# A change to a kernel

A Trainium2 kernel in raw Bass. Each change is traced through the code before it is run; then its result is given, and at the end why.

## The inputs

From the reference program:

~~~python
kernel_name = 'mk_recurrent_d1_jaxref_r8_88a42d'
~~~

The reference program's inputs, by name, type and shape:

~~~text
L0_attn_hidden_states: float32 [8, 512, 256]
L0_attn_Wq: float32 [256, 32, 64]
L0_attn_bq: float32 [32, 64]
L0_attn_Wk: float32 [256, 8, 64]
L0_attn_bk: float32 [8, 64]
L0_attn_Wv: float32 [256, 8, 64]
L0_attn_bv: float32 [8, 64]
L0_attn_Wo: float32 [32, 64, 256]
L0_attn_bo: float32 [256]
L0_attn_sinks: float32 [32]
L0_ffn_weight: float32 [256, 256]
L0_ffn_weight_scale: float32 []
L0_ffn_bias: float32 [256]
~~~

## The kernel

This version passes the check below. Parts that the changes do not touch are left out, as marked.

~~~python
from contextlib import ExitStack
import numpy as np
import concourse.bass as bass
import concourse.mybir as mybir
F32 = mybir.dt.float32
F32R = mybir.dt.float32r
BF16 = mybir.dt.bfloat16
U32 = mybir.dt.uint32
ALU = mybir.AluOpType
ACT = mybir.ActivationFunctionType
AX = mybir.AxisListType
P = 128
BATCH, SEQ, M = 8, 512, 256
HEADS, KV, D = 32, 8, 64
GROUP = HEADS // KV
TILES = SEQ // P
KT = M // P
HALF = D // 2
# ... lines 19 to 21 left out
NR = 2 * GROUP
DV = D + 1
V_SLOTS = KV + 1
W_K, W_V, W_Q = 0, QUADS * 2 * P, QUADS * 2 * P + KV * D
# ... lines 26 to 28 left out
SCALE = D ** -0.25
# ... lines 30 to 44 left out
BLOCKS = [[k for k in (t - 1, t + 1, t) if 0 <= k < TILES] for t in range(TILES)]
FIRST = [sum(len(b) for b in BLOCKS[:t]) for t in range(TILES + 1)]
CUT = [sum(len(b) - 1 for b in BLOCKS[:t]) for t in range(TILES + 1)]
NB, NCUT = FIRST[-1], CUT[-1]
def upto(eng, sem, count):
    if count > 0:
        eng.wait_ge(sem, count)
def stand_apart(eng, passed):
    eng.sem_inc(passed, 1)
def back(step, q, n):
    return (step, q - n) if q >= n else (step - 1, q - n + TILES)
def real(step):
    return 0 <= step < STEPS
# ... lines 58 to 76 left out
def gated_window_attention(nc, x, w_all, b_q, b_k, b_v, w_o, b_o, sinks, w_ffn, w_scale, b_ffn, rope_cos, rope_sin,
# ... lines 78 to 80 left out
    with ExitStack() as ctx:
        def sb(name, shape, dt):
            return ctx.enter_context(nc.sbuf_tensor(name, shape, dt))
# ... lines 84 to 91 left out
        v_bias = sb("v_bias", [P, KV * D], F32)
# ... lines 93 to 119 left out
        scale_row = sb("scale_row", [1, 4], F32)
        inv_scale = sb("inv_scale", [P, 1], F32)
        q_even = sb("q_even", [P, SEQ], F32)
        q_odd = sb("q_odd", [P, SEQ], F32)
        q_first = sb("q_first", [P, SEQ], F32)
        q_second = sb("q_second", [P, SEQ], F32)
        q_first_hi = sb("q_first_hi", [P, SEQ], F32)
        q_second_hi = sb("q_second_hi", [P, SEQ], F32)
        k_first = sb("k_first", [P, SEQ], F32)
        k_second = sb("k_second", [P, SEQ], F32)
        k_first_hi = sb("k_first_hi", [P, SEQ], F32)
        k_second_hi = sb("k_second_hi", [P, SEQ], F32)
        qT_full = sb("qT_full", [P, 2, GROUP, SEQ], F32R)
        qT_high = sb("qT_high", [P, 2, GROUP, SEQ], F32R)
        kT_high = sb("kT_high", [P, 3, SEQ], F32R)
# ... lines 135 to 141 stand in the diff
        sink_arg = sb("sink_arg", [P, 2, 2, GROUP], F32)
        sink_exp = sb("sink_exp", [P, 2, TILES, GROUP], F32)
        stage = sb("stage", [P, 2 * CHUNK], F32)
        prob = stage[:, 0:NP * GROUP * P].rearrange("p (s n) -> p s n", s=NP)
        den = sb("den", [P, GROUP], F32)
        rden = sb("rden", [P, GROUP], F32)
        o_norm = sb("o_norm", [P, GROUP, D], F32)
        oT_hi = sb("oT_hi", [P, 2, KT * P], F32R)
        oT_lo = sb("oT_lo", [P, 2, KT * P], F32R)
        def bank(name):
            return ctx.enter_context(nc.psum_tensor(name, [P, 512], F32))
        ring = [bank(f"ring{i}") for i in range(3)]
        score = [bank(f"score{i}") for i in range(2)]
        pv_bank = bank("pv_bank")
        acc = [bank(f"acc{i}") for i in range(2)]
        pv = pv_bank[:, 0:GROUP * DV].rearrange("p (h d) -> p h d", h=GROUP)
        def sem(name):
            return ctx.enter_context(nc.semaphore(name))
# ... lines 160 to 166 stand in the diff
        s_w_scaled = sem("w_scaled")
        s_x_got = sem("x_got")
        s_x_odd_got = sem("x_odd_got")
        s_x_even_got = sem("x_even_got")
        s_res_got = sem("res_got")
        s_out_put = sem("out_put")
        s_ln_bn = sem("ln_bn")
        s_ln_stat = sem("ln_stat")
        s_ln_eps = sem("ln_eps")
        s_ln_rstd = sem("ln_rstd")
        s_xn_done = sem("xn_done")
        s_ln_done = sem("ln_done")
        s_amax_done = sem("amax_done")
        s_amax_pe = sem("amax_pe")
        s_amax_self = sem("amax_self")
# ... lines 182 to 222 left out
        s_max_rows_done = sem("max_rows_done")
# ... lines 224 to 226 left out
        s_mh_done = sem("mh_done")
# ... lines 228 to 232 left out
        s_pv_pe = sem("pv_pe")
        s_norm_self = sem("norm_self")
        s_norm_done = sem("norm_done")
# ... lines 236 to 263 left out
        def _(sp):
            def load_x(m):
                if m >= 3:
                    sp.wait_ge(s_ln_done, m - 1)
                buf, got, _ = first_x(m)
                sp.dma_start(buf[:, :, :], x_t[m]).then_inc(got, 16)
            def load_chunk(n):
                if n >= 2:
                    sp.wait_ge(s_w_lo_done, n - 1)
                sp.dma_start(staged(n), chunks[n][0]).then_inc(stage_in[n % 2], 16)
            def keys_in(t):
                quad, r = t // QUAD, slice(t % QUAD, P, QUAD)
                sp.wait_ge(s_k_lo, 2 * quad + 2)
                upto(sp, s_score_pe, NB * (t - 2))
                upto(sp, s_kT_in, K_IN * t)
                for row, part in ((0, k_first_hi), (HALF, k_second_hi), (D, k_first_hi), (D + HALF, k_second_hi)):
                    sp.dma_start(kT_high[row:row + HALF, t % 3, :].bitcast(F32), part[r, :]).then_inc(s_kT_in, 16)
                for row, part in ((0, k_first), (HALF, k_second)):
                    sp.dma_start(kT_low[row:row + HALF, t % 3, :].bitcast(F32), part[r, :]).then_inc(s_kT_in, 16)
            def queries_in(a):
                parts = ((0, q_first, q_first_hi, s_first_lo, s_qT_first_in),
                         (HALF, q_second, q_second_hi, s_second_lo, s_qT_second_in))
                upto(sp, s_score_pe, NB * (a - 1))
                for row, low, high, ready, done in parts:
                    sp.wait_ge(ready, a + 1)
                    upto(sp, done, Q_IN * a)
                    sp.dma_start(qT_full[row:row + HALF, a % 2, :, :].bitcast(F32), low[:, :]).then_inc(done, 16)
                    sp.dma_start(qT_full[D + row:D + row + HALF, a % 2, :, :].bitcast(F32), high[:, :]) \
                        .then_inc(done, 16)
            def highs_in(b):
                sp.wait_ge(s_qT_first_in, Q_IN * (b + 1))
                sp.wait_ge(s_qT_second_in, Q_IN * (b + 1))
# ... lines 296 to 305 stand in the diff
            def step(it):
                n, k = it // KV, it % KV
                t, a, b = it + 2, it + 2, it + 1
                if real(b):
# ... lines 310 to 323 stand in the diff
                    keys_in(t)
                if k == 0 and n >= 1:
                    result(n - 1, 1)
                if it == 0:
                    sp.wait_ge(s_xq_done, 2)
                    sp.dma_start(x_in[:, :, :], x_t[1]).then_inc(s_x_got, 16)
                if k == 2 and 0 <= n < BATCH:
                    if n == 0:
                        sp.wait_ge(s_ln_done, BATCH)
                    else:
                        sp.wait_ge(s_out_put, 32 * n)
                    sp.dma_start(x_res[:, :, :], x_t[n]).then_inc(s_res_got, 16)
                if k == KV - 1 and 0 <= n < BATCH - 2:
                    sp.wait_ge(s_xq_done, 2 * n + 4)
                    sp.dma_start(x_in[:, :, :], x_t[n + 2]).then_inc(s_x_got, 16)
# ... lines 339 to 341 left out
            for dst, src in consts:
                sp.dma_start(dst, src).then_inc(s_const_in, 16)
# ... lines 344 to 346 left out
            load_chunk(3)
            for m in range(3, BATCH):
                load_x(m)
                if m + 1 < N_CHUNKS:
                    load_chunk(m + 1)
                if m == 5:
                    step(-2)
            for it in range(-1, STEPS + 1):
                step(it)
            sp.wait_ge(s_out_put, 32 * BATCH)
        @block.gpsimd
        def _(pool):
            nc.gpsimd.memset(ident[:, :], 0.0).then_inc(s_id_memset, 1)
            nc.gpsimd.memset(mask[:, :], 0.0).then_inc(s_id_memset, 1)
            nc.gpsimd.memset(eps[:, :], LN_EPS).then_inc(s_id_memset, 1)
# ... lines 362 to 370 stand in the diff
                                    base=0, pattern=[[-1, P]], channel_multiplier=1).then_inc(s_id_ready, 1)
            def rstd_of(i):
                pool.wait_ge(s_ln_stat, i + 1)
                nc.gpsimd.tensor_tensor(var_eps[:, :], moments[:, :, 1], eps[:, :], ALU.add).then_inc(s_ln_eps, 1)
                pool.wait_ge(s_ln_eps, i + 1)
                nc.gpsimd.tensor_tensor(rstd[:, :], var_eps[:, :], minus_half[:, :], ALU.pow).then_inc(s_ln_rstd, 1)
            def turn_even(a):
                pool.wait_ge(s_even_done, a + 1)
                upto(pool, s_qT_first_in, Q_IN * a)
                upto(pool, s_qT_second_in, Q_IN * a)
                nc.gpsimd.tensor_tensor(q_first[:, :], q_even[:, :], cos[:, :], ALU.mult).then_inc(s_rope, 1)
                nc.gpsimd.tensor_tensor(q_second[:, :], q_even[:, :], sin[:, :], ALU.mult).then_inc(s_rope, 1)
            def turn_odd(a):
                pool.wait_ge(s_odd_done, a + 1)
                nc.gpsimd.tensor_tensor(q_second_hi[:, :], q_odd[:, :], sin[:, :], ALU.mult).then_inc(s_rope, 1)
# ... lines 386 to 388 left out
            def turn_rest(a):
                nc.gpsimd.tensor_tensor(q_odd[:, :], q_odd[:, :], cos[:, :], ALU.mult).then_inc(s_rope, 1)
                pool.wait_ge(s_rope, 6 * a + 5)
                nc.gpsimd.tensor_tensor(q_second[:, :], q_second[:, :], q_odd[:, :], ALU.add).then_inc(s_rope, 1)
# ... lines 393 to 400 left out
            def keys_sum(quad):
# ... lines 402 to 404 left out
                nc.gpsimd.tensor_tensor(k_second[:, :], k_second[:, :], k_second_hi[:, :], ALU.add) \
# ... lines 406 to 412 left out
            def finish(n, j):
                pool.wait_ge(s_gated, n * 2 + j + 1)
                pool.wait_ge(s_res_got, 16 * n + 16)
                nc.gpsimd.tensor_tensor(x_res[:, 2 * j:2 * j + 2, :], x_res[:, 2 * j:2 * j + 2, :],
                                        gate[:, 2 * j:2 * j + 2, :], ALU.add).then_inc(s_fin_done, 1)
            def cut(c, q):
                for n, k in enumerate(BLOCKS[q]):
# ... lines 420 to 423 left out
                    pr = prob[:, q % 2 * 3 + n, :].rearrange("p (h n) -> p h n", h=GROUP)
                    stand_apart(pool, s_pool_passed)
                    nc.gpsimd.affine_select(out=pr, in_=pr, compare_op=ALU.is_ge, fill=0.0, base=0,
                                            pattern=[[0, GROUP], [sign, P]], channel_multiplier=-sign) \
# ... lines 428 to 451 left out
                        keys_low(quad)
                    if q == 3 and real(a):
                        second_low(a)
                    if k == 0 and n >= 1 and q in (1, 3):
                        finish(n - 1, q // 2)
            rstd_of(0)
            rstd_of(1)
            for it in range(-2, STEPS + 1):
                step(it)
        @block.scalar
        def _(act):
            def chunk_high(n):
                act.wait_ge(stage_in[n % 2], 16 * (n // 2 + 1))
                if n == FFN_CHUNK:
                    act.wait_ge(s_const_in, 16 * len(consts))
# ... lines 467 to 473 stand in the diff
                act.wait_ge(s_xT_pe, m * KT + k + 1)
                nc.scalar.activation(xT_hi[:, k, :], ring[2 - k][:, :], ACT.Copy).then_inc(s_xT_hi_done, 1)
            def xq_turned(m, k):
                act.wait_ge(s_xqT_pe, m * KT + k + 1)
                nc.scalar.activation(xqT[:, k, :], ring[2 - k][:, :], ACT.Copy).then_inc(s_xqT_done, 1)
            def scale_x(m):
                act.wait_ge(s_inv_ready, 1)
                act.wait_ge(s_xn_done, m + BATCH if m else 1)
                act.wait_ge(s_xT_pe, m * KT + KT)
                nc.scalar.activation(x_in[:, :, :], x_in[:, :, :], ACT.Copy, scale=inv_scale[:, 0:1]) \
                    .then_inc(s_x_scaled, 1)
            def ffn_exp(n, j):
                act.wait_ge(s_ffn_clamped, n * 2 + j + 1)
                nc.scalar.activation(ffn_e[:, :, :], ffn_e[:, :, :], ACT.Exp, scale=-1.0) \
                    .then_inc(s_ffn_exp, 1)
            def exps(c, q, n):
                act.wait_ge(s_score_pe, NB * c + FIRST[q] + n + 1)
                nc.scalar.activation(prob[:, q % 2 * 3 + n, :], score[(FIRST[q] + n) % 2][:, :], ACT.Exp) \
                    .then_inc(s_exp_done, 1)
            def even_out(a):
                act.wait_ge(s_q_pe, 2 * a + 1)
                upto(act, s_rope, 6 * (a - 1) + 2)
                nc.scalar.activation(q_even[:, :], ring[1][:, :], ACT.Identity,
                                     bias=q_bias[:, a % KV * 2:a % KV * 2 + 1]).then_inc(s_even_done, 1)
            def odd_out(a):
                act.wait_ge(s_q_pe, 2 * a + 2)
                upto(act, s_rope, 6 * a)
                nc.scalar.activation(q_odd[:, :], ring[1][:, :], ACT.Identity,
                                     bias=q_bias[:, a % KV * 2 + 1:a % KV * 2 + 2]).then_inc(s_odd_done, 1)
            def first_high(a):
                act.wait_ge(s_rope, 6 * a + 4)
                nc.scalar.activation(q_first_hi[:, :].bitcast(F32R), q_first[:, :], ACT.Copy).then_inc(s_first_hi, 1)
            def second_high(a):
                act.wait_ge(s_rope, 6 * a + 6)
                nc.scalar.activation(q_second_hi[:, :].bitcast(F32R), q_second[:, :], ACT.Copy) \
                    .then_inc(s_second_hi, 1)
            def keys_high(quad):
                act.wait_ge(s_k_summed, 2 * quad + 2)
                nc.scalar.activation(k_first_hi[:, :].bitcast(F32R), k_first[:, :], ACT.Copy).then_inc(s_k_hi, 1)
# ... lines 513 to 526 stand in the diff
                quad = 2 * n + 1 + k // 4
                for q in range(TILES):
                    fill = (it + 2) * TILES + q
                    other = chunk_at(n, k, q)
                    if it == 0 and q == 0:
                        scale_x(0)
                        act.wait_ge(s_w_lo_done, N_CHUNKS)
                    if q == 0 and real(a):
                        even_out(a)
                    if real(it):
                        exps(it, q, 0)
# ... lines 538 to 543 stand in the diff
                        x_high(other[1], 0)
                        x_high(other[1], 1)
                    if other is not None and other[0] == "xq":
                        xq_turned(n, 0)
# ... lines 548 to 557 stand in the diff
                        first_high(a)
                    if (k, q) in ((2, 0), (6, 2)) and quad < BATCH * QUADS:
                        keys_high(quad)
                    if it < 0 and fill + FIRST_CHUNKS < N_CHUNKS:
                        chunk_high(fill + FIRST_CHUNKS)
                    if (k, q) in ((2, 0), (4, 0)) and 0 <= n < BATCH:
# ... lines 564 to 569 stand in the diff
                x_high(0, k)
            for it in range(-2, STEPS + 1):
                step(it)
        @block.vector
        def _(dve):
            def statistics(buf, tiles):
                for t in tiles:
                    nc.vector.bn_stats(stats[:, t, :], buf[:, t, :]).then_inc(s_ln_bn, 1)
            def moments_of(i):
                upto(dve, s_xn_done, i)
                for t in range(TILES):
                    dve.wait_ge(s_ln_bn, TILES * i + t + 1)
                    stand_apart(dve, s_dve_passed)
                    last = nc.vector.bn_aggr(moments[:, t, :], stats[:, t, :])
                last.then_inc(s_ln_stat, 1)
            def normalise(i, buf, tiles):
                dve.wait_ge(s_ln_rstd, i + 1)
                for t in tiles:
                    last = nc.vector.tensor_scalar(buf[:, t, :], buf[:, t, :], moments[:, t, 0:1], rstd[:, t:t + 1],
                                                   ALU.subtract, ALU.mult)
                if TILES - 1 in tiles:
                    last.then_inc(s_xn_done, 1)
# ... lines 592 to 610 left out
            def quantise(m, j):
                val, big = x_in[:, 2 * j:2 * j + 2, :], ffn_e[:, :, :]
                dve.wait_ge(s_quant_self, 6 * m + 3 * j + 2)
                nc.vector.tensor_tensor(val, val, big, ALU.add).then_inc(s_quant_self, 1)
                dve.wait_ge(s_quant_self, 6 * m + 3 * j + 3)
                upto(dve, s_xqT_pe, KT * m)
                nc.vector.tensor_tensor(xq[:, 2 * j:2 * j + 2, :], val, big, ALU.subtract).then_inc(s_xq_done, 1)
            def x_low(m, k):
                dve.wait_ge(s_xT_hi_done, KT * m + k + 1)
                nc.vector.tensor_tensor(xT_lo[:, k, :], ring[2 - k][:, :], xT_hi[:, k, :].bitcast(F32),
                                        ALU.subtract).then_inc(s_xT_lo_done, 1)
            def ffn_bias_on(n, j):
                upto(dve, s_fin_done, (n - 1) * 2 + j + 1)
                dve.wait_ge(s_ffn_pe, n * 2 + j + 1)
                nc.vector.tensor_tensor(gate[:, 2 * j:2 * j + 2, :],
                                        ring[2][:, :].rearrange("p (t m) -> p t m", t=2),
                                        ffn_bias[:, :].rearrange("p (a m) -> p a m", a=1)
                                        .broadcast_to([P, 2, M]), ALU.add).then_inc(s_ffn_z, 1)
            def ffn_clamp(n, j):
                dve.wait_ge(s_ffn_z, n * 2 + 2)
                dve.wait_ge(s_xq_done, n * 2 + 2)
                upto(dve, s_gate_done, n * 2 + j)
                nc.vector.tensor_scalar(ffn_e[:, :, :], gate[:, 2 * j:2 * j + 2, :], SIGMOID_LOWEST, None,
                                        ALU.max).then_inc(s_ffn_clamped, 1)
            def ffn_one_more(n, j):
                dve.wait_ge(s_ffn_exp, n * 2 + j + 1)
                nc.vector.tensor_scalar(ffn_e[:, :, :], ffn_e[:, :, :], 1.0, None, ALU.add).then_inc(s_ffn_sum, 1)
# ... lines 638 to 642 left out
            def ffn_gate(n, j):
                dve.wait_ge(s_ffn_inverse, n * 8 + j * 4 + 4)
                pair = gate[:, 2 * j:2 * j + 2, :]
                nc.vector.tensor_tensor(pair, pair, ffn_e[:, :, :], ALU.mult).then_inc(s_gate_done, 1)
            def gated(n, j):
# ... lines 648 to 650 left out
                pair = gate[:, 2 * j:2 * j + 2, :]
                sums = ffn_e[:, :, :]
                nc.vector.tensor_tensor(sums, acc[j][:, :].rearrange("p (t m) -> p t m", t=2),
                                        out_bias[:, :].rearrange("p (a m) -> p a m", a=1).broadcast_to([P, 2, M]),
                                        ALU.add).then_inc(s_fin_read, 1)
                dve.wait_ge(s_fin_read, n * 2 + j + 1)
                nc.vector.tensor_tensor(pair, sums, pair, ALU.mult).then_inc(s_gated, 1)
            def keys_turn(quad, odd):
                dve.wait_ge(s_k_pe, 2 * quad + odd + 1)
                b = k_bias[:, quad % QUADS * 2 + odd:quad % QUADS * 2 + odd + 1]
                if odd:
                    parts = ((k_first_hi, sin), (k_second_hi, cos))
                else:
                    upto(dve, s_kT_in, K_IN * QUAD * quad)
                    parts = ((k_first, cos), (k_second, sin))
                for dst, turn in parts:
                    nc.vector.scalar_tensor_tensor(dst[:, :], ring[1][:, :], b, turn[:, :], ALU.add, ALU.mult) \
                        .then_inc(s_k_turned, 1)
            def values(m, t):
                dve.wait_ge(s_v_pe, TILES * m + t + 1)
                last = KV - 1 + m % 2
                nc.vector.tensor_tensor(v[:, 0:KV - 1, t, 0:D],
                                        ring[1][:, 0:(KV - 1) * D].rearrange("p (g d) -> p g d", d=D),
                                        v_bias[:, 0:(KV - 1) * D].rearrange("p (g d) -> p g d", d=D), ALU.add)
                nc.vector.tensor_tensor(v[:, last, t, 0:D], ring[1][:, (KV - 1) * D:], v_bias[:, (KV - 1) * D:],
                                        ALU.add).then_inc(s_v_done, 1)
            def maximum(b, q, h):
                dve.wait_ge(s_max_pe, TILES * GROUP * b + GROUP * q + heads_of(q).index(h) + 1)
                if q % 2 == 0 and h == 0:
                    upto(dve, s_neg_done, 2 * b + q // 2 - 2 + 1)
                k0, cols = window(q)
                m0 = (k0 - q + 1) * P
                stand_apart(dve, s_dve_passed)
                nc.vector.tensor_tensor_reduce(junk[:, h % 2, 0:cols], ring[h % 2][:, 0:cols], mask[:, m0:m0 + cols],
                                               1.0, LOWEST, ALU.add, ALU.max,
                                               row_max[:, q // 2, q % 2, h:h + 1]).then_inc(s_max_done, 1)
            def negated(s, pair):
                g, i = s % KV, 2 * s + pair
                dve.wait_ge(s_max_done, TILES * GROUP * s + 2 * GROUP * (pair + 1))
                upto(dve, s_sink_done, i - 1)
                n_s = neg_sink[:, g * GROUP:(g + 1) * GROUP].rearrange("p (a h) -> p a h", a=1) \
                    .broadcast_to([P, 2, GROUP])
# ... lines 693 to 715 stand in the diff
                dve.wait_ge(s_oT_hi_done, TILES * c + q + 1)
                nc.vector.tensor_tensor(oT_lo[:, q % 2, :], ring[2][:, 0:KT * P], oT_hi[:, q % 2, :].bitcast(F32),
                                        ALU.subtract).then_inc(s_oT_lo_done, 1)
            def largest():
                dve.wait_ge(s_ln_done, BATCH)
                nc.vector.tensor_reduce(amax[:, :], absmax[:, :], AX.X, ALU.max).then_inc(s_amax_done, 1)
                dve.wait_ge(s_amax_pe, 1)
                nc.vector.tensor_reduce(scale_row[:, 0:1], ring[2][0:1, 0:P], AX.X, ALU.max).then_inc(s_amax_self, 1)
                dve.wait_ge(s_amax_self, 1)
                nc.vector.tensor_scalar(scale_row[:, 1:2], scale_row[:, 0:1], 1.0 / FP8_MAX, SCALE_EPS, ALU.mult,
                                        ALU.max).then_inc(s_amax_self, 1)
                dve.wait_ge(s_amax_self, 2)
                nc.vector.reciprocal(scale_row[:, 2:3], scale_row[:, 1:2]).then_inc(s_amax_self, 1)
                dve.wait_ge(s_scale_pe, 1)
                nc.vector.tensor_copy(inv_scale[:, :], ring[2][:, 0:1]).then_inc(s_inv_ready, 1)
            def beside(it, n, k, q):
                m = n + 1
                fill = (it + 2) * TILES + q
                if it < 0:
                    if fill + 2 < BATCH:
                        buf, got, count = first_x(fill + 2)
                        dve.wait_ge(got, count)
                        statistics(buf, range(TILES))
                        moments_of(fill + 2)
                    if 3 <= fill + 2 <= BATCH:
                        measure(fill + 1)
                    if fill == BATCH - 1:
                        largest()
# ... lines 744 to 763 left out
                    elif slot == 2:
                        ffn_one_more(n, j)
                    elif 3 <= slot <= 6:
                        ffn_invert(n, j, slot - 3)
                    elif slot == 7:
                        ffn_gate(n, j)
                if k >= 6 and m < BATCH:
                    if (k, q) in ((6, 2), (7, 0)):
                        exponents(m, k - 6)
                    elif (k, q) in ((6, 3), (7, 1)):
                        quantise(m, k - 6)
            def step(it):
                n, k = it // KV, it % KV
                b = it + 1
                for q in range(TILES):
# ... lines 779 to 784 stand in the diff
                        if other[0] == "k":
                            keys_turn(other[1], other[2])
                        elif other[0] == "v":
                            values(other[1], other[2])
                        elif other[0] == "x":
                            x_low(other[1], 0)
# ... lines 791 to 808 stand in the diff
                        chunk_low(fill + FIRST_CHUNKS)
            nc.vector.memset(kT_low[D:D + 32, :, :].bitcast(F32), 1.0).then_inc(s_ones_ready, 1)
            dve.wait_ge(s_x_got, 16)
            statistics(x_in, range(TILES))
            moments_of(0)
            normalise(0, x_in, range(TILES))
            measure(0)
            chunk_low(0)
            x_low(0, 0)
            x_low(0, 1)
            chunk_low(1)
            dve.wait_ge(s_const_in, 16 * len(consts))
            nc.vector.tensor_scalar(neg_sink[:, :], neg_sink[:, :], -1.0, None, ALU.mult).then_inc(s_sink_negated, 1)
            dve.wait_ge(s_x_odd_got, 16)
            statistics(gate, range(TILES))
# ... lines 824 to 832 left out
        def _(pe):
            def turn_x(m, k):
                for t in range(TILES):
                    last = nc.tensor.transpose(ring[2 - k][:, t * P:(t + 1) * P], x_in[:, t, k * P:(k + 1) * P],
                                               ident[:, :])
                last.then_inc(s_xT_pe, 1)
            def turn_xq(m, k):
                for t in range(TILES):
                    last = nc.tensor.matmul(ring[2 - k][:, t * P:(t + 1) * P], xq[:, t, k * P:(k + 1) * P],
                                            ident_b[:, :], start=True, stop=True)
                last.then_inc(s_xqT_pe, 1)
            def ffn(n, j):
                pe.wait_ge(s_xqT_done, n * KT + KT)
                for t in range(2):
                    tile = 2 * j + t
                    for k in range(KT):
                        for part in (ffn_hi, ffn_lo):
                            last = nc.tensor.matmul(ring[2][:, t * M:(t + 1) * M], xqT[:, k, tile * P:(tile + 1) * P],
                                                    part[:, k * M:(k + 1) * M], start=(k == 0 and part is ffn_hi),
                                                    stop=(k == KT - 1 and part is ffn_lo))
                last.then_inc(s_ffn_pe, 1)
            def project(col, done):
                products = [(w, xs, k) for k in range(KT)
                            for w, xs in ((w_hi, xT_hi), (w_lo, xT_hi), (w_hi, xT_lo))]
                for n, (w, xs, k) in enumerate(products):
                    last = nc.tensor.matmul(ring[1][:, :], w[:, k, col:col + P], xs[:, k, :], start=(n == 0),
                                            stop=(n == len(products) - 1))
                last.then_inc(done, 1)
            def project_values(t):
                products = [(xs, w, k) for k in range(KT)
                            for xs, w in ((xT_hi, w_hi), (xT_hi, w_lo), (xT_lo, w_hi))]
                for n, (xs, w, k) in enumerate(products):
                    last = nc.tensor.matmul(ring[1][:, :], xs[:, k, t * P:(t + 1) * P], w[:, k, W_V:W_V + KV * D],
                                            start=(n == 0), stop=(n == len(products) - 1))
                last.then_inc(s_v_pe, 1)
            def queries(a, odd):
                if odd:
                    pe.wait_ge(s_even_done, a + 1)
                else:
                    upto(pe, s_max_done, TILES * GROUP * (a - 1) - GROUP)
# ... lines 873 to 879 left out
            def turn_max(s, pair):
                pe.wait_ge(s_neg_done, 2 * s + pair + 1)
                upto(pe, s_max_rows_done, 2 * s + pair)
                for t in range(2):
                    last = nc.tensor.matmul(ring[2][0:NR, t * P:(t + 1) * P], neg_parts[:, pair, t, :], ident_r[:, :],
                                            start=True, stop=True)
                last.then_inc(s_max_turned_pe, 1)
            def score_rows(b, q, h, it, slot):
# ... lines 888 to 897 left out
                done = TILES * GROUP * b + GROUP * q
                if h < 2:
                    upto(pe, s_max_done, done - (0 if h == 1 else 1 if q == 0 else 2))
                else:
                    pe.wait_ge(s_max_done, done + heads_of(q).index(h - 2) + 1)
                k0, cols = window(q)
                nc.tensor.matmul(ring[h % 2][:, 0:cols], qT_full[:, b % 2, h, q * P:(q + 1) * P],
                                 kT_high[:, b % 3, k0 * P:k0 * P + cols], start=True, stop=True).then_inc(s_max_pe, 1)
            def ring1_read(other):
                kind, i, j = other
                if kind == "k":
                    pe.wait_ge(s_k_turned, 4 * i + 2 * j + 2)
                elif kind == "v":
                    pe.wait_ge(s_v_done, TILES * i + j + 1)
                elif kind == "x":
                    pe.wait_ge(s_xT_lo_done, KT * i + KT)
                else:
                    pe.wait_ge(s_xqT_done, KT * i + KT)
            def scores(c, q, n):
                k, blk = BLOCKS[q][n], FIRST[q] + n
# ... lines 918 to 929 stand in the diff
                    if c % KV == 0:
# ... lines 931 to 937 stand in the diff
                                            v[:, slot, k, :], start=(n == 0), stop=(n == len(BLOCKS[q]) - 1))
                if h == GROUP - 1:
                    last.then_inc(s_pv_pe, 1)
            def turn_o(c, q):
                pe.wait_ge(s_norm_done, TILES * c + q + 1)
                upto(pe, s_oT_lo_done, TILES * c + q)
                o_flat = o_norm[:, :, :].rearrange("p h d -> p (h d)")
                for k in range(KT):
                    last = nc.tensor.transpose(ring[2][:, k * P:(k + 1) * P], o_flat[:, k * P:(k + 1) * P],
                                               ident[:, :])
                last.then_inc(s_oT_pe, 1)
            def out_project(c, q):
                fresh = c % KV == 0 and q % 2 == 0
                if fresh:
                    upto(pe, s_fin_read, (c // KV - 1) * 2 + q // 2 + 1)
                pe.wait_ge(s_oT_lo_done, TILES * c + q + 1)
                for k in range(KT):
                    for left, right in ((oT_hi, wo_hi), (oT_hi, wo_lo), (oT_lo, wo_hi)):
                        col = (c % KV * KT + k) * M
                        last = nc.tensor.matmul(acc[q // 2][:, (q % 2) * M:(q % 2 + 1) * M],
# ... lines 958 to 960 left out
                last.then_inc(s_wo_pe, 1)
            def largest():
                pe.wait_ge(s_amax_done, 1)
                pe.wait_ge(s_max_rows_done, 1)
                nc.tensor.transpose(ring[2][0:1, 0:P], amax[:, :], ident[:, :]).then_inc(s_amax_pe, 1)
                pe.wait_ge(s_amax_self, 3)
                nc.tensor.matmul(ring[2][:, 0:1], ones[:, :], scale_row[:, 2:3], start=True, stop=True) \
                    .then_inc(s_scale_pe, 1)
            def other_chunk(other, b, q):
                kind, i, j = other
                upto(pe, s_max_done, TILES * GROUP * b + GROUP * q)
# ... lines 972 to 983 left out
            def step(it):
                n, k = it // KV, it % KV
                b = it + 1
                for q in range(TILES):
                    other = chunk_at(n, k, q)
                    c1, c2, c3 = back(it, q, 1), back(it, q, 2), back(it, q, 3)
                    r, tile = back(it + 1, q, 1)
                    def ring2_free():
                        if real(c3[0]):
                            pe.wait_ge(s_oT_lo_done, TILES * c3[0] + c3[1] + 1)
                        elif it == 0 and q == 2:
                            pe.wait_ge(s_max_rows_done, 2)
                    def row(h):
                        if real(r):
                            score_rows(r, tile, h, it, q)
                    def weighed(h):
                        if real(c1[0]):
                            weigh(*c1, h)
                    def maxima_turn():
                        if q == 1 and real(it):
                            ring2_free()
                            if it == 0:
                                pe.wait_ge(s_inv_ready, 1)
                            turn_max(it, 1)
                        if q == 3 and real(b):
                            ring2_free()
                            turn_max(b, 0)
                    def heads_turn():
                        if real(c2[0]):
                            if q == 1 and real(it):
                                pe.wait_ge(s_max_rows_done, 2 * it + 2)
                            if q == 3 and real(b):
                                pe.wait_ge(s_max_rows_done, 2 * b + 1)
# ... lines 1017 to 1035 left out
                                turn_x(other[1], 0)
                            if other[0] == "xq":
                                pe.wait_ge(s_xq_done, 2 * n + 2)
                                ring2_free()
                                turn_xq(n, 0)
                            other_chunk(other, r, tile)
                        if (k, q) in ((1, 0), (1, 2)) and 0 <= n < BATCH:
                            ring2_free()
                            ffn(n, q // 2)
                    if q == 0:
                        weighed(0)
                        extra()
                        row(0)
                        weighed(1)
                        row(1)
                        weighed(2)
# ... lines 1052 to 1078 stand in the diff
            turn_x(0, 1)
            pe.wait_ge(s_xT_lo_done, KT)
            pe.wait_ge(s_w_lo_done, FIRST_CHUNKS)
            project(W_K, s_k_pe)
            pe.wait_ge(s_k_turned, 2)
            project(W_K + P, s_k_pe)
            for it in range(-2, STEPS + 1):
                step(it)
def kernel(L0_attn_hidden_states, L0_attn_Wq, L0_attn_bq, L0_attn_Wk, L0_attn_bk, L0_attn_Wv, L0_attn_bv, L0_attn_Wo,
           L0_attn_bo, L0_attn_sinks, L0_ffn_weight, L0_ffn_weight_scale, L0_ffn_bias):
    import concourse.bacc as bacc
    from concourse.bass_utils import run_bass_kernel_spmd
    def host(a):
        return np.asarray(a)
    wq = host(L0_attn_Wq).reshape(KT, P, KV, GROUP, HALF, 2).transpose(0, 1, 2, 5, 4, 3).reshape(KT, P, KV * 2 * P)
    wk = host(L0_attn_Wk).reshape(KT, P, QUADS, QUAD, HALF, 2).transpose(0, 1, 2, 5, 4, 3) \
        .reshape(KT, P, QUADS * 2 * P)
    wv = host(L0_attn_Wv).reshape(KT, P, KV * D)
    w_all = np.concatenate([wk, wv, wq], axis=2)
    b_q = host(L0_attn_bq).reshape(KV, GROUP, HALF, 2).transpose(2, 1, 0, 3).reshape(P, KV * 2)
# ... lines 1099 to 1101 left out
    inv_freq = np.float32(1.0) / np.float32(WAVELENGTH) ** (np.arange(D // 2, dtype=np.float32) * np.float32(2.0) / D)
# ... lines 1103 to 1105 left out
    arrays = {"x": host(L0_attn_hidden_states), "w_all": w_all, "b_q": b_q, "b_k": b_k,
              "b_v": host(L0_attn_bv).reshape(KV * D), "w_o": w_o, "b_o": host(L0_attn_bo),
# ... lines 1108 to 1117 left out
~~~

## The check

Each version is built for the chip and then run in the instruction-level simulator with its race detector on. The run must end, and the outputs must be finite and agree with the reference within bounds. A version can fail by a data race, a semaphore race, a deadlock, NaN or inf, wrong values, a read of memory that it has not written, or a refusal by the build. The simulator fills memory that was never written with NaN and refuses most reads of bytes that still belong to an earlier tile.

## Change 1, to the kernel above

~~~diff
--- before.py
+++ after.py
@@ -135,7 +135,8 @@
         kT_low = sb("kT_low", [P, 3, SEQ], F32R)
         v = sb("v", [P, V_SLOTS, TILES, DV], F32)
         neg_parts = sb("neg_parts", [P, 2, 2, NR], F32R)
-        turned_rows = sb("turned_rows", [NR, 2 * P], F32)
+        own_rows = sb("own_rows", [NR, GROUP], F32)
+        o_raw = sb("o_raw", [P, 2, GROUP * DV], F32)
         junk = sb("junk", [P, 2, 3 * P], BF16)
         row_max = sb("row_max", [P, 2, 2, GROUP], F32)
         neg_max = sb("neg_max", [P, 2, GROUP], F32)
@@ -160,7 +161,8 @@
         s_const_in = sem("const_in")
         s_id_memset = sem("id_memset")
         s_id_ready = sem("id_ready")
-        s_rows_in = sem("rows_in")
+        s_rows_self = sem("rows_self")
+        s_pv_done = sem("pv_done")
         s_ones_ready = sem("ones_ready")
         s_w_hi_done = sem("w_hi_done")
         s_w_lo_done = sem("w_lo_done")
@@ -296,10 +298,6 @@
                 upto(sp, s_qT_high_in, 16 * b)
                 sp.dma_start(qT_high[0:D, b % 2, :, :].bitcast(F32), qT_full[D:2 * D, b % 2, :, :].bitcast(F32)) \
                     .then_inc(s_qT_high_in, 16)
-            def rows_in(s, pair):
-                sp.wait_ge(s_max_rows_done, 2 * s + pair + 1)
-                sp.dma_start(qT_high[D:D + 2, s % 2, :, pair * 2 * P:(pair + 1) * 2 * P].bitcast(F32),
-                             turned_rows[:, :]).then_inc(s_rows_in, 16)
             def result(n, j):
                 sp.wait_ge(s_fin_done, n * 2 + j + 1)
                 sp.dma_start(out_t[n][:, 2 * j:2 * j + 2, :], x_res[:, 2 * j:2 * j + 2, :]).then_inc(s_out_put, 16)
@@ -310,14 +308,10 @@
                     highs_in(b)
                 if real(t) and t % QUAD:
                     keys_in(t)
-                if real(it):
-                    rows_in(it, 1)
                 if k == 0 and n >= 1:
                     result(n - 1, 0)
                 if real(t) and k == 2:
                     keys_in(t)
-                if real(it + 1):
-                    rows_in(it + 1, 0)
                 if real(a):
                     queries_in(a)
                 if real(t) and k == 6:
@@ -362,9 +356,15 @@
             nc.gpsimd.memset(minus_half[:, :], -0.5).then_inc(s_id_memset, 1)
             nc.gpsimd.memset(v[:, :, :, :], 1.0).then_inc(s_id_memset, 1)
             nc.gpsimd.memset(ones[:, :], 1.0).then_inc(s_ones_ready, 1)
-            pool.wait_ge(s_id_memset, 5)
+            nc.gpsimd.memset(own_rows[:, :], 1.0).then_inc(s_id_memset, 1)
+            pool.wait_ge(s_id_memset, 6)
             nc.gpsimd.affine_select(out=ident[:, :], in_=ident[:, :], compare_op=ALU.not_equal, fill=1.0, base=0,
                                     pattern=[[-1, P]], channel_multiplier=1).then_inc(s_id_ready, 1)
+            nc.gpsimd.affine_select(out=own_rows[:, :], in_=own_rows[:, :], compare_op=ALU.is_ge, fill=0.0, base=0,
+                                    pattern=[[-2, GROUP]], channel_multiplier=1).then_inc(s_rows_self, 1)
+            pool.wait_ge(s_rows_self, 1)
+            nc.gpsimd.affine_select(out=own_rows[:, :], in_=own_rows[:, :], compare_op=ALU.is_ge, fill=0.0, base=1,
+                                    pattern=[[2, GROUP]], channel_multiplier=-1).then_inc(s_id_ready, 1)
             nc.gpsimd.affine_select(out=mask[:, 0:P], in_=mask[:, 0:P], compare_op=ALU.is_ge, fill=MASKED, base=0,
                                     pattern=[[1, P]], channel_multiplier=-1).then_inc(s_id_ready, 1)
             nc.gpsimd.affine_select(out=mask[:, 2 * P:], in_=mask[:, 2 * P:], compare_op=ALU.is_ge, fill=MASKED,
@@ -467,7 +467,7 @@
                     nc.scalar.activation(staged(n), staged(n), ACT.Copy, scale=scale_w[:, 0:1]).then_inc(s_w_scaled, 1)
                     act.wait_ge(s_w_scaled, 1)
                 nc.scalar.activation(chunks[n][1], staged(n), ACT.Copy).then_inc(s_w_hi_done, 1)
-            act.wait_ge(s_id_ready, 3)
+            act.wait_ge(s_id_ready, 4)
             nc.scalar.activation(ident_b[:, :], ident[:, :], ACT.Copy).then_inc(s_id_ready, 1)
             nc.scalar.activation(ident_r[:, :], ident[:, :], ACT.Copy).then_inc(s_id_ready, 1)
             def x_high(m, k):
@@ -513,14 +513,20 @@
                 nc.scalar.activation(k_second_hi[:, :].bitcast(F32R), k_second[:, :], ACT.Copy).then_inc(s_k_hi, 1)
             def max_rows(s, pair):
                 act.wait_ge(s_max_turned_pe, 2 * s + pair + 1)
-                upto(act, s_rows_in, 16 * (2 * s + pair))
-                nc.scalar.activation(turned_rows[:, :].bitcast(F32R), ring[2][0:NR, 0:2 * P], ACT.Copy) \
-                    .then_inc(s_max_rows_done, 1)
+                for h in range(GROUP):
+                    last = nc.scalar.activation(qT_high[D:D + NR, s % 2, h, pair * 2 * P:(pair + 1) * 2 * P],
+                                                ring[2][0:NR, 0:2 * P], ACT.Copy, scale=own_rows[:, h:h + 1])
+                last.then_inc(s_max_rows_done, 1)
                 nc.scalar.activation(sink_exp[:, s % 2, 2 * pair:2 * pair + 2, :], sink_arg[:, pair, :, :], ACT.Exp) \
                     .then_inc(s_sink_done, 1)
             def o_high(c, q):
                 act.wait_ge(s_oT_pe, TILES * c + q + 1)
                 nc.scalar.activation(oT_hi[:, q % 2, :], ring[2][:, 0:KT * P], ACT.Copy).then_inc(s_oT_hi_done, 1)
+            def pv_out(c, q):
+                i = TILES * c + q
+                act.wait_ge(s_pv_pe, i + 1)
+                upto(act, s_norm_done, i - 1)
+                nc.scalar.activation(o_raw[:, q % 2, :], pv_bank[:, 0:GROUP * DV], ACT.Copy).then_inc(s_pv_done, 1)
             def step(it):
                 n, k = it // KV, it % KV
                 a, b = it + 2, it + 1
@@ -538,6 +544,10 @@
                         exps(it, q, 1)
                     if q == 0 and real(a):
                         odd_out(a)
+                    if q == 1 and real(it):
+                        max_rows(it, 1)
+                    if q == 3 and real(b):
+                        max_rows(b, 0)
                     if q == 3 and real(a):
                         second_high(a)
                     if other is not None and other[0] == "x":
@@ -548,10 +558,6 @@
                         xq_turned(n, 1)
                     if real(it) and len(BLOCKS[q]) > 2:
                         exps(it, q, 2)
-                    if q == 1 and real(it):
-                        max_rows(it, 1)
-                    if q == 3 and real(b):
-                        max_rows(b, 0)
                     if real(back(it, q, 2)[0]):
                         o_high(*back(it, q, 2))
                     if q == 2 and real(a):
@@ -564,6 +570,8 @@
                         ffn_exp(n, k // 2 - 1)
                     if (k, q) == (6, 0) and 1 <= n + 1 < BATCH:
                         scale_x(n + 1)
+                    if real(back(it, q, 1)[0]):
+                        pv_out(*back(it, q, 1))
             chunk_high(0)
             chunk_high(1)
             for k in range(KT):
@@ -693,23 +701,24 @@
                 nc.vector.scalar_tensor_tensor(neg_max[:, :, :], row_max[:, pair, :, :], -1.0, n_s, ALU.mult, ALU.min) \
                     .then_inc(s_small_self, 1)
                 dve.wait_ge(s_small_self, i + 1)
-                parts = neg_parts[:, pair, :, :].rearrange("p t (w h) -> p t w h", w=2)
-                nc.vector.tensor_copy(parts[:, :, 0, :], neg_max[:, :, :]).then_inc(s_mh_done, 1)
+                parts = neg_parts[:, pair, :, :].rearrange("p t (h w) -> p t h w", w=2)
+                nc.vector.tensor_copy(parts[:, :, :, 0], neg_max[:, :, :]).then_inc(s_mh_done, 1)
                 nc.vector.tensor_tensor(sink_arg[:, pair, :, :], neg_max[:, :, :], n_s, ALU.subtract)
                 dve.wait_ge(s_mh_done, i + 1)
-                nc.vector.tensor_tensor(parts[:, :, 1, :], neg_max[:, :, :], parts[:, :, 0, :].bitcast(F32),
+                nc.vector.tensor_tensor(parts[:, :, :, 1], neg_max[:, :, :], parts[:, :, :, 0].bitcast(F32),
                                         ALU.subtract).then_inc(s_neg_done, 1)
             def normalised(c, q):
                 i = TILES * c + q
                 dve.wait_ge(s_sink_done, 2 * c + q // 2 + 1)
-                dve.wait_ge(s_pv_pe, i + 1)
-                nc.vector.tensor_tensor(den[:, :], pv[:, :, D], sink_exp[:, c % 2, q, :], ALU.add) \
+                dve.wait_ge(s_pv_done, i + 1)
+                raw = o_raw[:, q % 2, :].rearrange("p (h d) -> p h d", h=GROUP)
+                nc.vector.tensor_tensor(den[:, :], raw[:, :, D], sink_exp[:, c % 2, q, :], ALU.add) \
                     .then_inc(s_norm_self, 1)
                 dve.wait_ge(s_norm_self, 2 * i + 1)
                 nc.vector.reciprocal(rden[:, :], den[:, :]).then_inc(s_norm_self, 1)
                 dve.wait_ge(s_norm_self, 2 * i + 2)
                 upto(dve, s_oT_pe, i)
-                nc.vector.tensor_tensor(o_norm[:, :, :], pv[:, :, 0:D],
+                nc.vector.tensor_tensor(o_norm[:, :, :], raw[:, :, 0:D],
                                         rden[:, :].rearrange("p (h a) -> p h a", a=1).broadcast_to([P, GROUP, D]),
                                         ALU.mult).then_inc(s_norm_done, 1)
             def o_low(c, q):
@@ -779,6 +788,8 @@
                     fill = (it + 2) * TILES + q
                     other = chunk_at(n, k, q)
                     r, tile = back(it + 1, q, 1)
+                    if real(back(it, q, 2)[0]):
+                        normalised(*back(it, q, 2))
                     if real(r):
                         maximum(r, tile, 0)
                     if other is not None:
@@ -791,18 +802,14 @@
                             x_low(other[1], 1)
                     beside(it, n, k, q)
                     for h in heads_of(tile)[1:]:
-                        if h == GROUP - 1 and q < 3 and real(back(it, q, 2)[0]):
-                            o_low(*back(it, q, 2))
                         if real(r):
                             maximum(r, tile, h)
+                    if real(back(it, q, 2)[0]):
+                        o_low(*back(it, q, 2))
                     if q == 0 and real(it):
                         negated(it, 1)
                     if q == 2 and real(b):
                         negated(b, 0)
-                    if q == 3 and real(back(it, q, 2)[0]):
-                        o_low(*back(it, q, 2))
-                    if real(back(it, q, 1)[0]):
-                        normalised(*back(it, q, 1))
                     if it < 0 and fill + 2 < BATCH:
                         normalise(fill + 2, first_x(fill + 2)[0], range(TILES))
                     if it < 0 and fill + FIRST_CHUNKS < N_CHUNKS:
@@ -918,12 +925,12 @@
                 if n == 0 and q == 0:
                     pe.wait_ge(s_qT_high_in, 16 * (c + 1))
                 if n == 0 and q % 2 == 0:
-                    pe.wait_ge(s_rows_in, 16 * (2 * c + q // 2 + 1))
+                    pe.wait_ge(s_max_rows_done, 2 * c + q // 2 + 1)
                 upto(pe, s_exp_done, NB * c + blk - 1)
                 nc.tensor.matmul(score[blk % 2][:, :], kT_high[:, c % 3, k * P:(k + 1) * P],
                                  qT_full[:, c % 2, :, q * P:(q + 1) * P], start=True, stop=False)
-                nc.tensor.matmul(score[blk % 2][:, :], kT_low[0:D + 2, c % 3, k * P:(k + 1) * P],
-                                 qT_high[0:D + 2, c % 2, :, q * P:(q + 1) * P], start=False, stop=True) \
+                nc.tensor.matmul(score[blk % 2][:, :], kT_low[0:D + NR, c % 3, k * P:(k + 1) * P],
+                                 qT_high[0:D + NR, c % 2, :, q * P:(q + 1) * P], start=False, stop=True) \
                     .then_inc(s_score_pe, 1)
             def weigh(c, q, h):
                 if h == 0:
@@ -931,7 +938,7 @@
                         pe.wait_ge(s_v_done, TILES * (c // KV) + min(q + 2, TILES))
                     pe.wait_ge(s_exp_done, NB * c + FIRST[q + 1])
                     pe.wait_ge(s_cut_done, NCUT * c + CUT[q + 1])
-                    upto(pe, s_norm_done, TILES * c + q)
+                    upto(pe, s_pv_done, TILES * c + q)
                 slot = c % KV if c % KV < KV - 1 else KV - 1 + c // KV % 2
                 for n, k in enumerate(BLOCKS[q]):
                     last = nc.tensor.matmul(pv[:, h, :], prob[:, q % 2 * 3 + n, h * P:(h + 1) * P],
@@ -1052,27 +1059,23 @@
                         row(2)
                     else:
                         row(0)
+                        maxima_turn()
+                        if it == -1 and q == 3:
+                            largest()
                         extra()
                         weighed(0)
                         if real(it) and len(BLOCKS[q]) > 2:
                             scores(it, q, 2)
-                        maxima_turn()
-                        if it == -1 and q == 3:
-                            largest()
                         row(2)
                         weighed(1)
                         row(1)
                         weighed(2)
                     heads_turn()
-                    if q == 3:
-                        row(3)
-                        weighed(3)
-                    else:
-                        weighed(3)
-                        row(3)
+                    row(3)
+                    weighed(3)
                     if real(c3[0]):
                         out_project(*c3)
-            pe.wait_ge(s_id_ready, 5)
+            pe.wait_ge(s_id_ready, 6)
             pe.wait_ge(s_ones_ready, 2)
             pe.wait_ge(s_xn_done, 1)
             turn_x(0, 0)
~~~

### Trace

1. The hunks in order.
- `turned_rows` goes; `own_rows` [8,4] F32 and `o_raw` [P,2,260] F32 arrive.
- `s_rows_in` goes; `s_rows_self` and `s_pv_done` arrive.
- SP loses `rows_in` and its two calls.
- Pool builds `own_rows`; `s_id_memset` is awaited at 6, and ACT waits `s_id_ready` at 4.
- ACT `max_rows` writes `qT_high[64:72]` directly, and `pv_out` copies `pv_bank` to `o_raw`. `max_rows` moves ahead of the chunk copies; `pv_out` ends the slot.
- DVE: `neg_parts` order becomes (h w), `normalised` reads `o_raw` and moves to the slot's start, and `o_low` follows all maxima.
- PE: `scores` uses 72 rows and waits `s_max_rows_done`; `weigh` waits `s_pv_done`.
- PE: for q != 0, `maxima_turn()` and `largest()` move before `extra()`. `row(3)` always precedes `weighed(3)`. The start waits for `s_id_ready` 6.

2. Setup counts. The memsets of ident, mask, eps, minus_half, v and own_rows make 6. `s_id_ready` gets ident, own_rows and two masks, which is 4; ACT adds 2, which is 6. The second in-place select waits `s_rows_self` 1, after the first. The selects keep p-2h >= 0 and 1+2h-p >= 0, so column h is one on rows 2h and 2h+1. ACT's first read comes after `act.wait_ge(s_id_ready, 4)`. These counts agree.

3. Do the eight rows carry the right numbers? `parts[:, :, :, 0]` puts the high part of head h in column 2h and the low part in 2h+1. The turned rows are then scaled by `own_rows[:, h:h+1]`, so head h keeps only its own two. `kT_low[D:D+32]` is memset to 1.0, covering rows 64..71. The matmul adds high plus low, as the two-row form did. The ACT operands start at partition 0 (input and scale) and 64 (output), all within 128. No row is left unwritten.

4. Is `qT_high` overwritten while it is still read? `max_rows(s, pair)` waits for `turn_max(s, pair)`, issued on PE after all scores of s-2. The Trainium skill's TensorE page states that matmuls complete in program order, so the old readers are finished. SP's `highs_in` writes rows 0..63 only. The four copies run in ACT's FIFO, and the last one carries the increment.

5. `pv_bank` and `o_raw`. Take i=5: `pv_out` waits `s_pv_pe` 6 and `s_norm_done` 4, so tile 3, the last user of slot 1, has been read. `normalised` waits `s_pv_done` 6. The next `weigh` at i=6 waits `s_pv_done` 6 before writing the bank. DVE no longer touches `pv_bank`, so PE and ACT alternate there. For i=0 both `upto` calls skip. This closes with `upto(pe, s_pv_done, TILES * c + q)`.

6. Steady slot, it=1, q=1. DVE starts with `normalised(0,3)`, fed by ACT's last action in slot 0. PE does row(0), then `ring2_free` waits for `o_low` of c3=(0,2), done in DVE slot 0. `turn_max(1,1)` needs `negated(1,1)`, also DVE slot 0. ACT runs `exps` 0 and 1, then `max_rows`, which needs no extra chunk. PE row(3) needs the head 1 maximum, which DVE takes before `o_low`. ACT `pv_out(1,0)` waits for weighed(3), which waits for nothing later on ACT. No cycle appears.

7. Ring 2 with the moved `maxima_turn`: could `extra` overwrite it at an odd q? The visible `ffn` calls are at q=0 and 2. For "x" and "xq" the slot comes from `chunk_at`, which is left out, as are some PE waits around it. In the printed old order an odd slot would have let `turn_max` follow `turn_x` before `row(1)`, with no printed wait for the ring 2 readers. This suggests even slots but does not prove them.

8. `largest()` on PE runs once, at it=-1, q=3. The new order there is `row(0)`, `maxima_turn()`, `largest()`, `extra()`. PE waits `s_amax_done` 1 and later `s_amax_self` 3, both supplied by DVE's `largest()`. Where does DVE issue it? In `beside`, `if fill == BATCH - 1`; fill = (-1+2)*4+3 = 7, the same slot.

9. DVE order in slot (-1,3): `maximum(r, tile, 0)`; then `if other is not None:` `keys_turn`, `values` or `x_low`; then `beside(it, n, k, q)`. If the slot carries a "v" chunk, `values` waits `dve.wait_ge(s_v_pe, TILES * m + t + 1)`. The producing `project_values` belongs to PE's `other_chunk` in `extra()`, which now sits behind `largest()`. PE would wait for amax, which DVE issues only after the chunk, and DVE would wait for the chunk. A "k" chunk closes the same circle through `s_k_pe`. In the old order `extra()` came first.

10. Does `chunk_at(-1, 7, 3)` hold a chunk? Its body is left out, so printed uses must decide. At c=0, q=0 `weigh` waits `s_v_done` min(0+2,4)=2, in PE slot (0,1), after that slot's `extra`. The q=0 slots carry the two query projections on ring 1. Two value tiles by slot (0,1) therefore put at least one in k=7 or earlier. The spare slot `last = KV - 1 + m % 2` is needed only if values of the next batch are written while head 7 still reads, so value chunks lie in k=7. The wait on q+2 tiles is a just-in-time pattern ending near the batch boundary, and (7,3) is the last slot before it. A value chunk in (-1,7,3) is very likely though not printed.

11. Remaining moves. At (-1,3) `maxima_turn` itself needs only `negated(0,0)` from DVE slot 2, so it can finish. `max_rows(0,0)` on ACT precedes chunk copies there, so `s_max_rows_done` 1 arrives. Only the amax handshake is turned round relative to the chunk.

12. Weighing. The new buffers, masks and `pv_done` counts hold. The fault met first is PE `largest()` ahead of `extra()`, against DVE's chunk ahead of `beside`. If the slot holds a k or v chunk, this is a cycle on every schedule, met before the first attention step. The remaining doubt is the unseen `chunk_at`. The forecast is a hang.

Verdict before the run: it deadlocks (chance of passing: 14 in 100).

### Result

The version deadlocked.

~~~text
DeadlockException: Deadlock detected!
simulate(): machine quiescent with 12 timeline(s) still parked — deadlock:
  Core 0: DVE waits for PE, PE waits for DVE.
  Core 0: DVE is stuck at I-8393 (TensorTensor, kernel.py:680): v_pe (Sem161) is 2 and must be >= 3. PE I-16120 (Matmult, kernel.py:872) would add 1, but comes 9 instructions after I-16109, where PE is stuck; 29 more instructions would add to it.
  Core 0: PE is stuck at I-16109 (EventSemaphore, just before kernel.py:972): amax_done (Sem120) is 0 and must be >= 1. DVE I-8396 (TensorReduce, kernel.py:730) would add 1, but comes 2 instructions after I-8393, where DVE is stuck.
  Core 0: ACT is stuck at I-4011 (EventSemaphore, just before kernel.py:483): inv_ready (Sem124) is 0 and must be >= 1. DVE I-8404 (TensorCopy, kernel.py:739) would add 1, but comes 6 instructions after I-8393, where DVE is stuck.
  Core 0: PL is stuck at I-1643
~~~

## Trying a fix

Step 9 found this cycle: DVE waits in `values` for `v_pe` 3 (it is 2), while PE waits in `largest()` for `amax_done` 1 (it is 0). A repair must issue PE's chunk before that handshake; `maxima_turn()` may stay early. The message is cut at PL.

~~~diff
--- before.py
+++ after.py
@@ -1061,7 +1061,7 @@
                         row(0)
                         maxima_turn()
+                        extra()
                         if it == -1 and q == 3:
                             largest()
-                        extra()
                         weighed(0)
                         if real(it) and len(BLOCKS[q]) > 2:
~~~

PE now issues the value chunk first, so `values` finishes and DVE reaches its own `largest()` in `beside`. `s_max_rows_done` 1 needs only the earlier `turn_max(0, 0)`, so the handshake closes. The value chunk uses `ring[1]` and the handshake `ring[2]`. The remaining risk is in later slots, which no run has reached: `maxima_turn()` still precedes `extra()`, and a left-out ring 2 chunk at an odd slot would race. Printed waits suggest even slots, so a pass is likely. Chance of passing: 77 in 100.

The patched version passed the check.

The pass confirms that issuing `extra()` before `largest()` removes the cycle; the patched version was not run on a chip. It cures the fault and gives up only `largest()` ahead of the chunk. "A repair must" is too strong: DVE `largest()` before its chunk is another place. "needs only" is false: ACT's `last.then_inc(s_max_rows_done, 1)` counts too. The forecast's even slots were a guess at left-out lines.

## Why change 1 failed

Each engine issues in order, so PE must not put a wait for DVE's side of a handshake ahead of the work that DVE waits for before it reaches that side. The rule comes from the code and the message. Before the change, PE's `extra()` preceded `largest()`, matching DVE's chunk before `beside`. A chip would hang as well (not run); the Trainium skill's page on debugging hangs names an unsatisfiable set of semaphore waits as a cause.

The trace in hindsight. The forecast was right, with the right cause. Steps 8 and 9 decided it and hold. Recounted: fill 7, memsets 6, `s_id_ready` 4 then 6, and `weigh` wanting 2 value tiles at c=0, q=0; all hold. Step 10 inferred the chunk in (-1,7,3) from printed uses because `chunk_at` is left out; the stuck `values` wait settles that it is a value tile. Step 7's doubt about the moved `maxima_turn` and ring 2 is settled for the simulator by the patched version, which keeps `maxima_turn()` before `extra()`.

To carry over. When one engine's handshake with another is moved ahead of other work of the first, list what the second waits for before it reaches its side of the handshake, and check that none of it depends on work that the first now issues after its wait, including in one-time slots such as `it == -1, q == 3`.
